# A change to a kernel

A Trainium2 kernel in raw Bass. Each change is traced through the code before it is run; then its result is given, and at the end why.

## The inputs

The reference program's inputs, by name, type and shape:

~~~text
x: float32 [8, 256, 256]
ctx_2048: float32 [8, 64, 256]
mask_BxS2_bk0: bool [8, 64]
L0_attn_A_factors: float32 [5, 2, 2]
L0_attn_W_b_rank: float32 [256, 64]
L0_attn_W_b_state: float32 [64, 32]
L0_attn_W_c_rank: float32 [32, 64]
L0_attn_W_c_model: float32 [64, 256]
L0_attn_D_vec: float32 [256]
L0_ffn_gate_w: float32 [1024, 256]
L0_ffn_gate_b: float32 [1024]
L0_ffn_val_w: float32 [1024, 256]
L0_ffn_val_b: float32 [1024]
L0_ffn_out_w: float32 [256, 1024]
L0_ffn_out_b: float32 [256]
L1_attn_W_in: float32 [256, 768]
L1_attn_b_in: float32 [768]
L1_attn_W_out: float32 [256, 256]
L1_attn_b_out: float32 [256]
L1_xattn_wq: float32 [256, 2048]
L1_xattn_wk: float32 [256, 512]
L1_xattn_wv: float32 [256, 512]
L1_xattn_wo: float32 [2048, 256]
L1_xattn_wk_ctx: float32 [256, 512]
L1_xattn_wv_ctx: float32 [256, 512]
L1_xattn_q_norm_w: float32 [128]
L1_xattn_k_norm_w: float32 [128]
L1_ffn_weight: float32 [256, 256]
L1_ffn_scale: float32 [256]
L1_ffn_expert_masks: float32 [32, 256, 256]
L1_ffn_router_w: float32 [32, 256]
~~~

## The kernel

This version passes the check below. Parts that the changes do not touch are left out, as marked.

~~~python
import numpy as np
import concourse.bass as bass
from concourse import mybir
from contextlib import ExitStack
B, S, D = 8, 256, 256
P = 128
J, C = S // P, D // P
T = 64
R, NS = 64, 32
LV = 5
HID = 1024
HC = HID // P
NH, DH = 16, 16
XH, XG, XD = 16, 4, 128
GH = XH // XG
# ... lines 16 to 18 left out
STARTS = ((0, 128, 256, 448), (0, 256, 512, 832))
# ... lines 20 to 27 left out
LN_EPS, RMS_EPS = 1e-5, 1e-6
# ... lines 29 to 31 left out
MIX, CROSS, FFN, SELF, HYBRID, MOE = range(6)
def decoder_kernel(nc, I, out, rows, results):
    F32, BF, U8, U32 = mybir.dt.float32, mybir.dt.bfloat16, mybir.dt.uint8, mybir.dt.uint32
    ALU, ACT, AX = mybir.AluOpType, mybir.ActivationFunctionType, mybir.AxisListType
    ds = bass.ds
    with ExitStack() as ctx:
        def sb(name, shape, dt=F32):
            return ctx.enter_context(nc.sbuf_tensor(name, shape, dt))
        def sem(name):
            return ctx.enter_context(nc.semaphore(name))
        X = sb("X", [P, B, J, D])
        ident = sb("ident", [P, P])
        identb = sb("identb", [P, P], BF)
        ones = sb("ones", [P, P])
        halves = sb("halves", [P, 16])
# ... lines 47 to 84 left out
        kw = sb("kw", [P, XD])
        kws = sb("kws", [P, XD])
        cosq = sb("cosq", [P, J, XD])
        sinq = sb("sinq", [P, J, XD])
        cosk = sb("cosk", [P, J, XD])
        sink = sb("sink", [P, J, XD])
# ... lines 91 to 106 left out
        small = sb("small", [P, 512])
        def cut(at, shape, dt=F32, src=arena):
            n = 1
            for s in shape:
                n *= s
            words = n if dt == F32 else n // 2
            v = src[:, at:at + words]
            if dt != F32:
                v = v.bitcast(dt)
            if len(shape) > 1:
                names = "abcd"[:len(shape)]
                v = v.rearrange(f"p ({' '.join(names)}) -> p {' '.join(names)}",
                                **dict(zip(names[1:], shape[1:])))
            return v
        PS = ctx.enter_context(nc.psum_tensor("PS", [P, 8, 512], F32))
        def bank(n, k=1):
# ... lines 123 to 133 left out
        s_x = sem("s_x")
# ... lines 135 to 156 left out
        d_pq, d_q, d_k2, d_s, d_mx, d_nm, d_e, d_t, d_pt, d_pv, d_r, d_o, d_ot, d_oc, d_y, d_yb = (
            sem(n) for n in ("d_pq", "d_q", "d_k2", "d_s", "d_mx", "d_nm", "d_e", "d_t", "d_pt",
                             "d_pv", "d_r", "d_o", "d_ot", "d_oc", "d_y", "d_yb"))
# ... lines 160 to 168 stand in the diff
            sem(n) for n in ("f_l", "f_lg", "f_m", "f_i", "f_if", "f_oh", "f_nm", "f_e", "f_row"))
        f_count, f_rank, f_base, f_tex = (sem(n) for n in ("f_count", "f_rank", "f_base", "f_tex"))
        f_tp, f_xh, f_r1, f_xm, f_xl, f_y, f_yo = (
# ... lines 172 to 180 left out
        def bc(ap, shape):
            return ap.broadcast_to(shape)
        def held(eng, s, value):
            eng.wait_ge(s, value)
            eng.sem_inc(s_held, 1)
# ... lines 186 to 201 left out
        def after(eng, s, value):
            if type(value) is not int or value > 0:
                eng.wait_ge(s, value)
# ... lines 205 to 208 left out
        ternaries = cut(0, (3 * C * HID,), BF, early)
        wstage = EW[:, :, :].rearrange("p e n -> p (e n)").bitcast(F32)[:, 0:3 * C * HID]
        spare = EW[:, :, :].rearrange("p e n -> p (e n)").bitcast(F32)
        mring = cut(0, (4, C * D), F32, spare); ering = cut(2048, (4, C * D), BF, spare)
        experts_dram = results.rearrange("(e p) d -> e p d", p=P).bitcast(BF)
        bSC = cut(5120, (J, T)); bP = cut(5248, (J, T)); bPT = cut(5376, (S,))
        junk = cut(0, (C * HID // B,))
        b_nm = small[:, 0:2]; b_sum = small[:, 2:4]; b_ri = small[:, 4:6]; b_rv = small[:, 6:8]
        cXQ = cut(0, (J, D)); cXB = cut(512, (J, D), BF); cXT = cut(768, (C, S), BF)
        cHG = cut(1024, (HID,)); cHS = cHG; cHV = cut(2048, (HID,)); cH = cut(3072, (HID,))
        cHR = cut(4096, (HID,)); cHQ = cut(5120, (HID,), BF); cHT = cut(5632, (HC, P), BF); cY = cut(0, (J, D), F32, early2)
        c_gx = small[:, 8:10]; c_rx = small[:, 10:12]; c_sx = small[:, 12:14]
        c_new = small[:, 14:18]; c_cur = small[:, 18:22]
        c_hm = small[:, 22:23]; c_rh = small[:, 23:24]; c_sh = small[:, 24:25]
        c_so = small[:, 26:28]
        dQ = cut(0, (2, S)); dK = cut(0, (NH, S), F32, early); dV = cut(512, (J, D))
        dSS = cut(1024, (2, 4, S)); dP = cut(3072, (2, 4, S)); dPT = cut(5120, (2, 8, P))
        dO = cut(7168, (J, D)); dOT = cut(7680, (C, S)); dY = dO
        d_max = small[:, 32:40].rearrange("p (a b) -> p a b", a=2)
        d_neg = small[:, 40:48].rearrange("p (a b) -> p a b", a=2)
        d_sum = small[:, 48:80]; d_ri = small[:, 80:112]
# ... lines 230 to 236 stand in the diff
        eVB = [flat_in[:, 0:512], cut(6912, (512,), F32, spare)]
        eVA = [flat_in[:, 512:1024], cut(7424, (512,), F32, spare)]
        eVC = [flat_in[:, 1024:1536], w_out[:, :, :].rearrange("p c n -> p (c n)")]
        eSQ = mask[:, :, :].rearrange("p b t -> p (b t)")
        eOT = cut(0, (XH, S), F32, early)
        e_ks = small[:, 112:124].rearrange("p (a b) -> p a b", a=3)
        e_kp = small[:, 124:136].rearrange("p (a b) -> p a b", a=3)
        e_rks = small[:, 136:148].rearrange("p (a b) -> p a b", a=3)
        e_q2 = small[:, 148:156].rearrange("p (a b) -> p a b", a=2)
        e_q3 = small[:, 156:160]
        e_rqs = small[:, 432:440].rearrange("p (a b) -> p a b", a=2)
        e_max = small[:, 164:168]
        e_neg = small[:, 168:176].rearrange("p (a b) -> p a b", a=2)
        e_sum = small[:, 176:184].rearrange("p (a b) -> p a b", a=2)
        e_inv = small[:, 184:188]
        sIN = cut(0, (RING, 2, D))
        sXH = cut(2048, (RING, 2, C * P), BF); sXM = cut(3072, (RING, 2, C * P), BF)
        sXL = cut(4096, (RING, 2, C * P), BF); sR = cut(5120, (RING, 2 * C * P))
        fOH = cut(7168, (TOK, NE), BF); fSLOT = cut(0, (TOK, NE))
        before = cut(7424, (P,), BF); onesb = cut(7488, (P,), BF)
        lower = cut(7552, (NE,)); upto = cut(7584, (NE,)); tilesB = cut(7616, (P,)); past = cut(7744, (TILES,))
        fLG = cut(7808, (J, NE)); fE = cut(7872, (J, NE)); fBASE = cut(7936, (NE,))
        zeros = cosT[:, :, :].rearrange("p j d -> p (j d)")
        sY = cut(0, (RING, QT, D), F32, early)[0:HT]
        fROW = cut(0, (TOK, D), F32, early2)
        fBACK = cut(0, (TOK, D))
        f_m8 = small[:, 192:208].rearrange("p (a b) -> p a b", a=2)
        f_i8 = small[:, 208:224].bitcast(U32).rearrange("p (a b) -> p a b", a=2)
        f_if_ = small[:, 224:226]; f_neg = small[:, 226:228]
        f_sm = small[:, 232:248]; f_w = small[:, 248:264]
        f_slot = small[:, 264:280]; f_slotu = small[:, 280:296].bitcast(U32)
        f_tiles = small[0:NE, 296:297]; f_incl = small[0:NE, 297:298]
        f_ex = small[0:1, 304:304 + TILES]; f_exu = small[0:1, 368:368 + TILES].bitcast(U32)
        mark = {}
        @block.vector
        def _(dve):
# ... lines 273 to 279 left out
            def ln_stats(phase, b):
# ... lines 281 to 283 left out
                else:
                    dve.wait_ge(s_x, n - B + 1)
# ... lines 286 to 296 left out
            def ln_apply(phase, b):
# ... lines 298 to 308 left out
                dve.tensor_reduce(c_gx, XN[:, :, :], AX.X, ALU.max, apply_absolute_value=True).then_inc(c_q, 1)
# ... lines 310 to 351 left out
            def mixer(b, nxt):
# ... lines 353 to 355 left out
                dve.tensor_tensor(batch(b), batch(b), bank(1).rearrange("p (j d) -> p j d", j=J), ALU.add)\
                    .then_inc(s_x, 1)
# ... lines 358 to 364 left out
            def clip(b, k):
# ... lines 366 to 369 left out
                dve.tensor_scalar(w, w, -1.0, MAGIC, ALU.max, ALU.add).then_inc(s_clip, 1)
            def read_out(b):
                dve.wait_ge(b_o2, b + 1)
                dve.tensor_tensor(batch(b), batch(b), bank(3).rearrange("p (j d) -> p j d", j=J), ALU.add)\
                    .then_inc(s_x, 1)
            def cross(b):
# ... lines 376 to 378 left out
                dve.scalar_tensor_tensor(bSC, PS[:, 1, 0:J * T].rearrange("p (j t) -> p j t", j=J),
                                         1.0 / 16, bc(mbias[:, ds(b, 1), :], [P, J, T]),
                                         ALU.mult, ALU.add).then_inc(b_c, 1)
                dve.wait_ge(b_c, b + 1)
                dve.tensor_reduce(b_nm, bSC, AX.X, ALU.max, negate=True).then_inc(b_m, 1)
# ... lines 384 to 391 left out
                dve.tensor_tensor(b_rv, b_ri, bc(valid[:, ds(b, 1)], [P, J]), ALU.mult).then_inc(b_v2, 1)
                dve.wait_ge(b_v2, b + 1)
                dve.tensor_tensor(bP, bP, bc(b_rv.unsqueeze(2), [P, J, T]), ALU.mult).then_inc(b_p, 1)
# ... lines 395 to 416 left out
            def step_size(b, j):
                u = J * b + j
                dve.wait_ge(c_h, u + 1)
                dve.tensor_reduce(c_hm, cH, AX.X, ALU.max, apply_absolute_value=True).then_inc(c_a, 1)
# ... lines 421 to 427 left out
            def narrow(b, j):
# ... lines 429 to 434 left out
                if j == J - 1:
                    last.then_inc(s_x, 1)
# ... lines 437 to 458 left out
            def self_keys(b, heads):
                dve.wait_ge(d_pq, b + 1)
                for h in heads:
                    last = dve.tensor_scalar(dK[:, h, :], PS[:, 5, 0:S], bqk[:, 2:3], hmask[:, h:h + 1],
                                             ALU.add, ALU.mult)
                if h == NH // 2 - 1:
                    last.then_inc(d_k1, 1)
            def self_values(b):
                dve.wait_ge(d_pv, 8 * b)
                dve.tensor_tensor(dV, bank(6).rearrange("p (j d) -> p j d", j=J),
                                  bc(b_v[:, :].unsqueeze(1), [P, J, D]), ALU.add).then_inc(d_vv, 1)
            def self_finish(b):
                dve.wait_ge(d_y, b + 1)
                dve.tensor_tensor(dY, bank(2).rearrange("p (j d) -> p j d", j=J),
                                  bc(b_o[:, :].unsqueeze(1), [P, J, D]), ALU.add).then_inc(d_yb, 1)
                dve.wait_ge(d_yb, b + 1)
                dve.tensor_tensor(batch(b), batch(b), dY, ALU.add).then_inc(s_x, 1)
            def square_key(b, k):
                n = P if k else T
                dve.wait_ge(e_sq, 3 * b + k + 1)
# ... lines 479 to 502 stand in the diff
                    n = (j + 1) * P
                    if i >= 2:
                        dve.wait_ge(d_e, u - 1)
                    held(dve, d_s, u + 1)
                    for hh in range(4):
                        last = dve.tensor_tensor_reduce(
                            dSS[:, i % 2, hh, 0:n], PS[:, 4 + 2 * (i % 2) + hh // 2, (hh % 2) * S:(hh % 2) * S + n],
                            causal[:, j, 0:n], 1.0, LOWEST, ALU.add, ALU.max, d_max[:, i % 2, hh:hh + 1])
# ... lines 511 to 542 left out
                dve.tensor_tensor(dO.rearrange("p j (h k) -> p (j h) k", k=DH),
                                  bank(3).rearrange("p (h k) -> p h k", k=DH),
                                  bc(d_ri.unsqueeze(2), [P, J * NH, DH]), ALU.mult).then_inc(d_o, 1)
# ... lines 546 to 550 left out
            const(dve.tensor_scalar(kw[:, :], kw[:, :], float(XD) ** 0.5, None, ALU.mult))
            const(dve.tensor_scalar(kws[:, :], kws[:, :], float(XD) ** 0.5, None, ALU.mult))
            for dst, tab, w in ((cosq, cosT, qw), (sinq, sinT, qws), (cosk, cosT, kw), (sink, sinT, kws)):
                const(dve.tensor_tensor(dst[:, :, :], tab[:, :, :], bc(w[:, :].unsqueeze(1), [P, J, XD]), ALU.mult),
                      "tables")
            over_batches(dve, SELF, self_attention)
            for k in range(3):
                square_key(0, k)
# ... lines 559 to 585 stand in the diff
            def masked_max(v, i, tiles):
                j = i // XG
                after(dve, e_nm, v)
                after(dve, e_t, v - 3)
                for t in tiles:
                    n = WIDTHS[j][t]
                    end = 288 + QB * (2 - t % 2)
                    held(dve, e_s, GH * v + t + 1)
                    dve.tensor_tensor_reduce(probs(i, t), PS[:, 3 + t % 2, 0:n], kmask[:, end - n:end],
                                             1.0, LOWEST, ALU.add, ALU.max, e_max[:, t:t + 1]).then_inc(e_mx, 1)
                if GH - 1 not in tiles:
                    return
                dve.wait_ge(e_mx, GH * v + GH)
                dve.tensor_scalar(e_neg[:, i % 2, :], e_max, -1.0, None, ALU.mult).then_inc(e_nm, 1)
            def normalise(v, i):
                dve.wait_ge(e_e, v + 1)
                dve.reciprocal(e_inv, e_sum[:, i % 2, :]).then_inc(e_ri, 1)
                dve.wait_ge(e_ri, v + 1)
                for t in range(GH):
                    last = dve.tensor_scalar(probs(i, t), probs(i, t), e_inv[:, t:t + 1], None, ALU.mult)
                last.then_inc(e_p, 1)
            def turned_probs(v, i):
                dve.wait_ge(e_t, v + 1)
                after(dve, e_pv, v)
                if i < XG:
# ... lines 611 to 614 left out
            def hybrid_finish(b, j):
                dve.wait_ge(e_y, J * b + j + 1)
                dve.tensor_tensor(tokens(b, j), tokens(b, j), PS[:, 2, 0:D], ALU.add)\
                    .then_inc(s_x if j else e_yf, 1)
            def hybrid(b, par, nxt):
                former = type(b) is not int or b > 0
                for i in range(8):
                    u = 8 * b + i
                    further = [i + k < 8 or nxt[0] == HYBRID for k in range(4)]
                    if i >= 2 or former:
                        turned_probs(u - 2, (i - 2) % 8)
# ... lines 626 to 633 stand in the diff
                        ln_apply(*nxt)
                    if 2 <= i <= 4 and nxt[0] == HYBRID:
                        square_key(nxt[1], i - 2)
                    if i == 4:
                        if nxt[0] == HYBRID:
# ... lines 639 to 642 left out
                    if i == 5 and nxt[0] == HYBRID:
                        turn_key(nxt[1], 2)
                    if i == 7:
# ... lines 646 to 657 stand in the diff
            for i in (6, 7):
                turned_probs(8 * B - 8 + i, i)
            hybrid_finish(B - 1, 1)
            ln_stats(MOE, 1)
            dve.wait_ge(s_x, MOE * B)
# ... lines 663 to 666 left out
            const(dve.tensor_tensor(upto[0:NE, :], lower[0:NE, :], ident[0:NE, 0:NE], ALU.add), "routing")
            def route(b):
# ... lines 669 to 676 left out
                held(dve, f_lg, b + 1)
# ... lines 678 to 702 left out
            const(dve.tensor_scalar(tilesB[0:NE, :], ones[0:NE, :], f_tiles, None, ALU.mult), "tiles")
# ... lines 704 to 723 left out
            def scale(k, n, u):
                after(dve, s_stored[k], 16 * n)
                dve.wait_ge(f_y, u + 1)
                dve.tensor_tensor(sY[:, k], bank(4 + 2 * (k % 2), 2)[0:HT, :].rearrange("p (t d) -> p t d", t=QT),
                                  bc(esc[0:HT, :].unsqueeze(1), [HT, QT, D]), ALU.mult).then_inc(f_yo, 1)
# ... lines 729 to 739 left out
            for b in range(B):
# ... lines 741 to 746 left out
                last.then_inc(s_x, 1)
        @block.sync
        def _(sp):
            sp.dma_start(X[:, :, :, :], I["x"].rearrange("b (j p) d -> p b j d", p=P)).then_inc(s_lx, 16)
# ... lines 751 to 797 left out
            sp.wait_ge(s_x, MOE * B)
# ... lines 799 to 813 left out
            with sp.Fori(0, B) as b:
                sp.wait_ge(s_x, MOE * B + b + 1)
                sp.dma_start(out[ds(b, 1)].rearrange("a (j p) d -> p (a j) d", p=P),
                             X[:, ds(b, 1), :, :].rearrange("p a j d -> p (a j) d")).then_inc(s_out, 16)
            sp.wait_ge(s_out, 16 * B)
        @block.gpsimd
        def _(pool):
            pool.memset(halves[:, :], -0.5).then_inc(s_pc, 1)
# ... lines 822 to 827 left out
            def rstds(phase, b):
                n = phase * B + b
                held(pool, s_mv, n + 1)
                pool.tensor_scalar(ve[:, :], mv[:, :, 1], LN_EPS, None, ALU.add).then_inc(s_ve, 1)
                pool.wait_ge(s_ve, n + 1)
                pool.tensor_tensor(rstd[:, :], ve[:, :], halves[:, 0:J], ALU.pow).then_inc(s_rs, 1)
# ... lines 834 to 846 left out
            def masked_experts(b, nxt):
                rstds(*nxt)
                for e in range(4):
                    pool.wait_ge(s_mld[e], 16 * b + 16)
                    after(pool, s_mkept[e], 16 * b)
# ... lines 852 to 859 left out
            def key_squares(b, k):
                n = P if k else T
# ... lines 862 to 898 stand in the diff
                pool.tensor_tensor(e_rqs[:, i % 2, :], e_q3, halves[:, 0:GH], ALU.pow).then_inc(e_rq, 1)
            def hybrid(b, par, nxt):
                more = nxt[0] == HYBRID
                for i in range(8):
                    u = 8 * b + i
# ... lines 904 to 911 stand in the diff
                    if i == 1 and more:
                        key_squares(nxt[1], 0)
# ... lines 914 to 934 stand in the diff
                rstds(MOE, b)
            pool.wait_ge(s_c, mark["slots"])
# ... lines 937 to 940 left out
            def low_parts(n):
                for k in range(RING):
                    u = RING * n + k
                    after(pool, f_y, u - RING + 1)
# ... lines 945 to 955 left out
        def _(act):
            def turned_copy(b, par, at):
                act.wait_ge(s_xtp, HYBRID * B + b + 1)
                src = bank(at).rearrange("p (c s) -> p c s", c=C)
                act.activation(eXT[:, par, :, T:T + S], src, ACT.Copy)
                act.activation(eXT[:, par, :, 0:T], src[:, :, S - T:S], ACT.Copy).then_inc(s_xt, 1)
            def xt_copy(nxt, used=(), at=0):
# ... lines 963 to 968 left out
                act.activation(dst, src, ACT.Copy).then_inc(s_xt, 1)
            act.wait_ge(s_pc, 4)
            xt_copy((MIX, 0))
            def mixer(b, nxt):
                xt_copy(nxt, [(a_mm, b + 1)])
                for k in range(3):
                    act.wait_ge(s_lw, 48)
                    act.wait_ge(s_abs, 3 * b + k)
                    act.activation(junk, wstage[:, ds(C * HID * k + C * HID // B * b, C * HID // B)], ACT.Abs,
                                   accum_out=wpart[:, k, ds(b, 1)]).then_inc(s_abs, 1)
            over_batches(act, MIX, mixer)
            def cross(b, nxt):
                def ready(k):
                    n = 3 * b + k
                    at = ds(C * HID * k + C * HID // B * b, C * HID // B)
# ... lines 984 to 988 left out
                for j in range(J):
                    last = act.activation(bP[:, j, :], bSC[:, j, :], ACT.Exp, bias=b_nm[:, j:j + 1],
                                          accum_out=b_sum[:, j:j + 1])
# ... lines 992 to 995 left out
                act.activation(bPT[0:T, :], PS[0:T, 2, 0:S], ACT.Copy).then_inc(b_tc, 1)
# ... lines 997 to 999 left out
            def turned(b, j):
# ... lines 1001 to 1003 left out
                act.activation(cHT.rearrange("p a b -> p (a b)"), bank(5).bitcast(BF), ACT.Copy).then_inc(c_ht, 1)
            def ffn(b, nxt):
                for j in range(J):
# ... lines 1007 to 1016 left out
                    act.activation(cHR, cH, ACT.Identity, bias=magic[:, 0:1], scale=c_sh).then_inc(c_hr, 1)
# ... lines 1018 to 1032 left out
            def self_finish(b):
                act.wait_ge(d_ot, b + 1)
                act.activation(dOT.rearrange("p c s -> p (c s)"), bank(1), ACT.Copy).then_inc(d_oc, 1)
            def raw_keys(b, k, at=2):
# ... lines 1037 to 1039 left out
                act.activation(eKR[0:n, k, :], PS[0:n, at, :], ACT.Copy).then_inc(e_kr, 1)
            def turned_keys(b, par, k, at=2):
# ... lines 1042 to 1044 left out
                act.activation(eKT[:, par, :, start:start + n],
                               PS[:, at, 0:XG * n].rearrange("p (g n) -> p g n", g=XG), ACT.Copy).then_inc(e_kc, 1)
# ... lines 1047 to 1050 left out
            def self_attention(b, nxt):
                def exps(i):
                    j, u = i // 4, 8 * b + i
                    n = (j + 1) * P
                    act.wait_ge(d_nm, u + 1)
                    if i >= 2:
                        act.wait_ge(d_t, u - 1)
                    for hh in range(4):
                        h = j * NH + 4 * (i % 4) + hh
                        last = act.activation(dP[:, i % 2, hh, 0:n], dSS[:, i % 2, hh, 0:n], ACT.Exp,
                                              bias=d_neg[:, i % 2, hh:hh + 1], scale=0.25,
                                              accum_out=d_sum[:, h:h + 1])
                    last.then_inc(d_e, 1)
# ... lines 1064 to 1066 left out
                for i in range(8):
                    if i + 1 < 8:
                        exps(i + 1)
                    if i % 2 == 0:
# ... lines 1071 to 1075 left out
                        act.activation(dPT[:, 0, :, :].rearrange("p a b -> p (a b)")[:, 0:n],
                                       bank(1, 2)[:, 0:n], ACT.Copy).then_inc(d_pt, 1)
# ... lines 1078 to 1086 left out
                    for k in range(3):
                        raw_keys(0, k, 4 + k)
            act.wait_ge(s_c, mark["bk_head"])
# ... lines 1090 to 1114 stand in the diff
                act.activation(ePT[:, 0:512], PS[:, 5, :], ACT.Copy).then_inc(e_pta, 1)
            def outputs(b, i):
                j, g = i // XG, i % XG
                act.wait_ge(e_pv, 8 * b + i + 1)
                if g == 0:
                    after(act, e_y, J * b + (j - 1))
                act.activation(eOT[:, GH * g:GH * g + GH, j * P:(j + 1) * P].rearrange("p h (t q) -> p h t q", t=4),
                               PS[:, 0, :].rearrange("p (t h q) -> p h t q", t=4, h=GH), ACT.Copy).then_inc(e_oc, 1)
            def values(b, par, k):
                act.wait_ge(e_v, 3 * b + k + 1)
                if k == 0:
                    act.activation(eVC[par][0:T, :], PS[0:T, 2, :], ACT.Copy)
                    act.activation(eVA[par][T:P, :], PS[T:P, 2, :], ACT.Copy).then_inc(e_vr, 1)
                elif k == 1:
                    act.activation(eVB[par], PS[:, 2, :], ACT.Copy).then_inc(e_vr, 1)
                else:
                    act.activation(eVA[par][0:T, :], PS[0:T, 2, :], ACT.Copy).then_inc(e_vr, 1)
            def hybrid(b, par, nxt):
                former = type(b) is not int or b > 0
                more = nxt[0] == HYBRID
                for i in range(8):
                    u = 8 * b + i
                    further = [i + k < 8 or more for k in range(4)]
# ... lines 1138 to 1149 left out
                    if i == 3 and more:
                        raw_keys(nxt[1], 2)
                    if i == 5 and more:
# ... lines 1153 to 1162 stand in the diff
                        outputs(b - 1, i + 6)
                    if i == 0:
                        values(b, par, 1)
                    if i == 1 and more:
                        raw_keys(nxt[1], 0)
                    if i == 2 and more:
                        raw_keys(nxt[1], 1)
                    if i == 5 and more:
# ... lines 1171 to 1182 stand in the diff
                turned_probs(8 * B - 8 + i)
                outputs(B - 1, i)
            def keep(b):
                act.wait_ge(s_xn, MOE * B + b + 1)
                act.activation(fROW[:, ds(J * b, J), :], XN[:, :, :], ACT.Copy).then_inc(f_row, 1)
            def route(b, nxt):
# ... lines 1189 to 1192 left out
                for j in range(J):
                    last = act.activation(fE[:, j, :], fLG[:, j, :], ACT.Exp, bias=f_neg[:, j:j + 1],
                                          accum_out=f_sm[:, ds(J * b + j, 1)])
# ... lines 1196 to 1203 left out
            def parts(n):
                for k in range(RING):
# ... lines 1206 to 1208 left out
                    act.activation(sXH[:, k].rearrange("p t n -> p (t n)"), bank(k), ACT.Copy).then_inc(f_xh, 1)
                    act.wait_ge(f_r1, u + 1)
                    act.activation(sXM[:, k].rearrange("p t n -> p (t n)"), sR[:, k, :], ACT.Copy).then_inc(f_xm, 1)
# ... lines 1212 to 1219 left out
        def _(pe):
            def product(dst, lhs, rhs, first=True, last=True):
                return pe.matmul(dst, lhs, rhs, start=first, stop=last)
            def xt_turn(phase, b, to=0):
# ... lines 1224 to 1226 left out
                for c in range(C):
                    for j in range(J):
                        at = c * S + j * P
# ... lines 1230 to 1244 left out
            def mixer(b, nxt):
                pe.wait_ge(s_xt, b + 1)
                pe.wait_ge(s_x, b)
# ... lines 1248 to 1264 left out
            def cross(b, nxt):
# ... lines 1266 to 1273 left out
                pe.wait_ge(s_x, CROSS * B + b)
# ... lines 1275 to 1278 left out
            pe.wait_ge(s_x, CROSS * B)
# ... lines 1280 to 1345 left out
            pe.wait_ge(s_x, FFN * B)
# ... lines 1347 to 1369 left out
            def keys(b, par, k, at=2):
                n = P if k else T
                if k:
                    pe.wait_ge(s_xt, HYBRID * B + b + 1)
# ... lines 1374 to 1385 left out
            def self_attention(b, nxt):
# ... lines 1387 to 1402 left out
                def turn(i):
# ... lines 1404 to 1408 left out
                    for hh in range(4):
                        for k in range(j + 1):
                            at = (hh * (j + 1) + k) * P
# ... lines 1412 to 1448 left out
            pe.wait_ge(s_x, SELF * B)
# ... lines 1450 to 1453 left out
            def project_out(b, j):
                pe.wait_ge(e_oc, 8 * b + XG * (j + 1))
# ... lines 1456 to 1458 left out
            def values(b, par, k):
# ... lines 1460 to 1462 left out
                    else:
                        last = product(PS[:, 2, :], eXT[:, par, c, k * P:(k + 1) * P], wv[:, c, :], c == 0, c == C - 1)
# ... lines 1465 to 1479 stand in the diff
                pe.wait_ge(e_qc, v + 1)
                for t in tiles:
                    after(pe, e_mx, GH * v + t - 1)
                    product(PS[:, 3 + t % 2, 0:WIDTHS[j][t]], eQT[:, t * P:(t + 1) * P],
                            eKT[:, par, g, 0:WIDTHS[j][t]]).then_inc(e_s, 1)
            def turn_probs(v, i):
                j = i // XG
                pe.wait_ge(e_p, v + 1)
                for t in range(GH):
                    at = STARTS[j][t]
                    for k in range((WIDTHS[j][t] + P - 1) // P):
                        n = min(P, WIDTHS[j][t] - k * P)
                        last = pe.transpose(PS[0:n, 5 + k, t * P:(t + 1) * P], eP[:, i % 4, at + k * P:at + k * P + n],
                                            ident[:, :])
                last.then_inc(e_t, 1)
            def outputs(v, i, par):
                j, g = i // XG, i % XG
                at = slice(g * XD, (g + 1) * XD)
                pe.wait_ge(e_pta, v + 1)
                after(pe, e_oc, v)
                product(PS[:, 0, :], eVA[par][:, at], ePT[:, 0:512], True, False)
                pe.wait_ge(e_ptd, v + 1)
                if j == 0:
                    product(PS[:, 0, 256:512], eVB[par][0:T, at], ePT[0:T, 768:1024], False, True).then_inc(e_pv, 1)
                    return
                product(PS[:, 0, :], eVB[par][:, at], ePT[:, 512:1024], False, False)
                product(PS[:, 0, 256:512], eVC[par][0:T, at], ePT[0:T, 1024:1280], False, True).then_inc(e_pv, 1)
            def hybrid(b, par, nxt):
                former = type(b) is not int or b > 0
                more = nxt[0] == HYBRID
                for i in range(8):
                    u = 8 * b + i
                    further = [i + k < 8 or more for k in range(4)]
# ... lines 1513 to 1515 left out
                    if i < 7:
                        pe.wait_ge(e_qc, u + 2)
# ... lines 1518 to 1550 left out
                    if further[1]:
                        scores(u + 1, (i + 1) % 8, pars[1], (2, 3))
                    if further[2]:
# ... lines 1554 to 1565 left out
                        if i == 4 and former:
                            pe.wait_ge(s_x, HYBRID * B + b)
                        if i == 5 and more:
                            pe.wait_ge(e_kc, 3 * b + 5)
                        if i == 6 and more:
# ... lines 1571 to 1577 stand in the diff
            raw_query(0, 0, 0)
            pe.wait_ge(e_kr, 3)
            for k in range(3):
# ... lines 1581 to 1592 stand in the diff
            outputs(8 * B - 1, 7, 1)
            pe.wait_ge(e_yf, B)
# ... lines 1595 to 1616 left out
            pe.wait_ge(s_c, mark["tiles"])
# ... lines 1618 to 1702 left out
~~~

## The check

Each version is built for the chip and then run in the instruction-level simulator with its race detector on. The run must end, and the outputs must be finite and agree with the reference within bounds. A version can fail by a data race, a semaphore race, a deadlock, NaN or inf, wrong values, a read of memory that it has not written, or a refusal by the build. The simulator fills memory that was never written with NaN and refuses most reads of bytes that still belong to an earlier tile.

## Change 1, to the kernel above

~~~diff
--- before.py
+++ after.py
@@ -160,9 +160,9 @@
         e_ct, e_k, e_v, e_vr = (sem(n) for n in ("e_ct", "e_k", "e_v", "e_vr"))
         e_kr, e_sq, e_ssq, e_ve, e_rk, e_ka, e_kb, e_kf, e_kt, e_kc = (
             sem(n) for n in ("e_kr", "e_sq", "e_ssq", "e_ve", "e_rk", "e_ka", "e_kb", "e_kf", "e_kt", "e_kc"))
-        e_q, e_qr, e_qs, e_qb, e_qa, e_qq, e_qv, e_rq, e_qf, e_qt, e_qc, e_s, e_mx, e_nm, e_e, e_ri, \
+        e_q, e_qs, e_qb, e_qa, e_qv, e_rq, e_qf, e_qt, e_qc, e_s, e_mx, e_nm, e_e, e_ri, \
             e_p, e_t, e_pta, e_ptd, e_pv, e_oc, e_y, e_yf = (
-                sem(n) for n in ("e_q", "e_qr", "e_qs", "e_qb", "e_qa", "e_qq", "e_qv", "e_rq",
+                sem(n) for n in ("e_q", "e_qs", "e_qb", "e_qa", "e_qv", "e_rq",
                                  "e_qf", "e_qt", "e_qc", "e_s", "e_mx", "e_nm", "e_e", "e_ri", "e_p",
                                  "e_t", "e_pta", "e_ptd", "e_pv", "e_oc", "e_y", "e_yf"))
         f_l, f_lg, f_m, f_i, f_if, f_oh, f_nm, f_e, f_row = (
@@ -230,7 +230,7 @@
         eKR = cut(0, (3, 512), F32, early2); eKB = cut(1536, (2, 512), F32, early2)
         eKF = cut(2560, (3, 512), F32, early2)
         eP = cut(0, (4, 1152)); ePT = cut(4608, (1280,))
-        eQR = cut(5888, (2, 512)); eQB = cut(6912, (512,)); eQA = cut(7424, (512,)); eQT = cut(7936, (512,))
+        eQA = cut(5888, (2, 512)); eQB = cut(6912, (2, 512)); eQT = cut(7936, (512,))
         eKT = cut(3072, (2, XG, KEYS), F32, spare)
         eXT = cut(5632, (2, C, T + S), F32, spare)
         flat_in = w_in[:, :, :].rearrange("p c n -> p (c n)")
@@ -479,24 +479,27 @@
                 dve.tensor_reduce(e_ks[0:n, k, :], eKF[0:n, k, :].rearrange("p (g d) -> p g d", g=XG),
                                   AX.X, ALU.add).then_inc(e_ssq, 1)
             def turn_key(b, k):
-                n = T if k == 0 else P
+                n = P if k else T
+                kr = eKR[0:n, k, :].rearrange("p (g d) -> p g d", g=XG)
+                kf = eKF[0:n, k, :].rearrange("p (g d) -> p g d", g=XG)
+                scale = bc(e_rks[0:n, k, :].unsqueeze(2), [n, XG, XD])
+                dve.wait_ge(e_ssq, 3 * b + k + 1)
+                if k == 0:
+                    dve.tensor_tensor(kf, kr, bc(kw[0:n, :].unsqueeze(1), [n, XG, XD]), ALU.mult).then_inc(e_ka, 1)
+                else:
+                    dve.tensor_tensor(kf, kr, bc(cosk[:, k - 1, :].unsqueeze(1), [n, XG, XD]), ALU.mult)
+                    halves_in = eKR[:, k, :].rearrange("p (g u v) -> p g u v", g=XG, u=2)
+                    halves_out = eKB[:, k - 1, :].rearrange("p (g u v) -> p g u v", g=XG, u=2)
+                    for h in range(2):
+                        last = dve.tensor_tensor(halves_out[:, :, h, :], halves_in[:, :, 1 - h, :],
+                                                 bc(sink[:, k - 1, 64 * h:64 * h + 64].unsqueeze(1), [P, XG, 64]),
+                                                 ALU.mult)
+                    last.then_inc(e_kb, 1)
+                    dve.wait_ge(e_kb, 2 * b + k)
+                    dve.tensor_tensor(eKF[:, k, :], eKF[:, k, :], eKB[:, k - 1, :], ALU.add).then_inc(e_ka, 1)
+                dve.wait_ge(e_ka, 3 * b + k + 1)
                 dve.wait_ge(e_rk, 3 * b + k + 1)
-                tab = cosk[:, k - 1, :] if k else kw[0:T, :]
-                for g in range(XG):
-                    at = slice(g * XD, (g + 1) * XD)
-                    last = dve.scalar_tensor_tensor(eKF[0:n, k, at], eKR[0:n, k, at], e_rks[0:n, k, g:g + 1],
-                                                    tab, ALU.mult, ALU.mult)
-                if k == 0:
-                    last.then_inc(e_kf, 1)
-                    return
-                last.then_inc(e_ka, 1)
-                dve.wait_ge(e_ka, 2 * b + k)
-                dve.wait_ge(e_kb, 2 * b + k)
-                for g in range(XG):
-                    at = slice(g * XD, (g + 1) * XD)
-                    last = dve.scalar_tensor_tensor(eKF[:, k, at], eKB[:, k - 1, at], e_rks[:, k, g:g + 1],
-                                                    eKF[:, k, at], ALU.mult, ALU.add)
-                last.then_inc(e_kf, 1)
+                dve.tensor_tensor(kf, kf, scale, ALU.mult).then_inc(e_kf, 1)
             def self_attention(b, nxt):
                 def masked_max(i):
                     j, u = i // 4, 8 * b + i
@@ -559,27 +562,26 @@
             for k in range(3):
                 turn_key(0, k)
             self_finish(B - 1)
-            def sum_squares(v, i):
-                dve.wait_ge(e_qs, v + 1)
-                after(dve, e_qv, v - 1)
-                dve.tensor_reduce(e_q2[:, i % 2, :], eSQ.rearrange("p (g d) -> p g d", g=GH), AX.X, ALU.add)\
-                    .then_inc(e_qq, 1)
-            def turn_query(v, i):
+            def rotate_query(v, i):
                 j = i // XG
+                dve.wait_ge(e_q, v + 1)
+                after(dve, e_qt, v - 1)
+                dve.tensor_tensor(eQA[:, i % 2, :].rearrange("p (g d) -> p g d", g=GH),
+                                  PS[:, 1, :].rearrange("p (g d) -> p g d", g=GH),
+                                  bc(cosq[:, j, :].unsqueeze(1), [P, GH, XD]), ALU.mult)
+                q = PS[:, 1, :].rearrange("p (g u v) -> p g u v", g=GH, u=2)
+                qb = eQB[:, i % 2, :].rearrange("p (g u v) -> p g u v", g=GH, u=2)
+                for h in range(2):
+                    last = dve.tensor_tensor(qb[:, :, h, :], q[:, :, 1 - h, :],
+                                             bc(sinq[:, j, 64 * h:64 * h + 64].unsqueeze(1), [P, GH, 64]), ALU.mult)
+                last.then_inc(e_qa, 1)
+            def finish_query(v, i):
+                dve.wait_ge(e_qa, v + 1)
+                dve.tensor_tensor(eQA[:, i % 2, :], eQA[:, i % 2, :], eQB[:, i % 2, :], ALU.add).then_inc(e_qb, 1)
+                dve.wait_ge(e_qb, v + 1)
                 dve.wait_ge(e_rq, v + 1)
-                after(dve, e_qt, v)
-                for h in range(GH):
-                    at = slice(h * XD, (h + 1) * XD)
-                    last = dve.scalar_tensor_tensor(eQA[:, at], eQR[:, i % 2, at], e_rqs[:, i % 2, h:h + 1],
-                                                    cosq[:, j, :], ALU.mult, ALU.mult)
-                last.then_inc(e_qa, 1)
-                dve.wait_ge(e_qa, v + 1)
-                dve.wait_ge(e_qb, v + 1)
-                for h in range(GH):
-                    at = slice(h * XD, (h + 1) * XD)
-                    last = dve.scalar_tensor_tensor(eQA[:, at], eQB[:, at], e_rqs[:, i % 2, h:h + 1],
-                                                    eQA[:, at], ALU.mult, ALU.add)
-                last.then_inc(e_qf, 1)
+                q = eQA[:, i % 2, :].rearrange("p (g d) -> p g d", g=GH)
+                dve.tensor_tensor(q, q, bc(e_rqs[:, i % 2, :].unsqueeze(2), [P, GH, XD]), ALU.mult).then_inc(e_qf, 1)
             def probs(i, t):
                 j = i // XG
                 return eP[:, i % 4, STARTS[j][t]:STARTS[j][t] + WIDTHS[j][t]]
@@ -626,8 +628,10 @@
                     if further[1]:
                         masked_max(u + 1, (i + 1) % 8, (0, 1))
                     if further[2]:
-                        turn_query(u + 2, (i + 2) % 8)
+                        finish_query(u + 2, (i + 2) % 8)
                     normalise(u, i)
+                    if further[3]:
+                        rotate_query(u + 3, (i + 3) % 8)
                     if i == 0:
                         ln_stats(*nxt)
                     if i == 1:
@@ -646,12 +650,10 @@
                         hybrid_finish(b, 0)
                     if further[1]:
                         masked_max(u + 1, (i + 1) % 8, (2, 3))
-                    if further[3]:
-                        sum_squares(u + 3, (i + 3) % 8)
-            for v in range(2):
-                sum_squares(v, v)
-                turn_query(v, v)
-            sum_squares(2, 0)
+            for v in range(3):
+                rotate_query(v, v)
+                if v < 2:
+                    finish_query(v, v)
             masked_max(0, 0, (0, 1))
             masked_max(0, 0, (2, 3))
             over_pairs(dve, hybrid)
@@ -862,37 +864,14 @@
                 pool.wait_ge(e_kr, 3 * b + k + 1)
                 after(pool, e_kt, 3 * b + k - 2)
                 pool.tensor_tensor(eKF[0:n, k, :], eKR[0:n, k, :], eKR[0:n, k, :], ALU.mult).then_inc(e_sq, 1)
-            def key_sines(b, k):
-                after(pool, e_kf, 3 * b + k - 2)
-                kr = eKR[:, k, :].rearrange("p (g u v) -> p g u v", g=XG, u=2)
-                kb = eKB[:, k - 1, :].rearrange("p (g u v) -> p g u v", g=XG, u=2)
-                for h in range(2):
-                    last = pool.tensor_tensor(kb[:, :, h, :], kr[:, :, 1 - h, :],
-                                              bc(sink[:, k - 1, 64 * h:64 * h + 64].unsqueeze(1), [P, XG, 64]),
-                                              ALU.mult)
-                last.then_inc(e_kb, 1)
             def key_scales(b, k):
                 n = P if k else T
                 held(pool, e_ssq, 3 * b + k + 1)
                 pool.tensor_scalar(e_kp[0:n, k, :], e_ks[0:n, k, :], RMS_EPS * XD, None, ALU.add).then_inc(e_ve, 1)
                 pool.wait_ge(e_ve, 3 * b + k + 1)
                 pool.tensor_tensor(e_rks[0:n, k, :], e_kp[0:n, k, :], halves[0:n, 0:XG], ALU.pow).then_inc(e_rk, 1)
-            def query_squares(v, i):
-                pool.wait_ge(e_qr, v + 1)
-                after(pool, e_qq, v)
-                pool.tensor_tensor(eSQ, eQR[:, i % 2, :], eQR[:, i % 2, :], ALU.mult).then_inc(e_qs, 1)
-            def query_sines(v, i):
-                j = i // XG
-                after(pool, e_qf, v)
-                q = eQR[:, i % 2, :].rearrange("p (g u v) -> p g u v", g=GH, u=2)
-                qb = eQB.rearrange("p (g u v) -> p g u v", g=GH, u=2)
-                for h in range(2):
-                    last = pool.tensor_tensor(qb[:, :, h, :], q[:, :, 1 - h, :],
-                                              bc(sinq[:, j, 64 * h:64 * h + 64].unsqueeze(1), [P, GH, 64]),
-                                              ALU.mult)
-                last.then_inc(e_qb, 1)
             def query_scales(v, i):
-                held(pool, e_qq, v + 1)
+                held(pool, e_qs, v + 1)
                 pool.tensor_scalar(e_q3, e_q2[:, i % 2, :], RMS_EPS * XD, None, ALU.add).then_inc(e_qv, 1)
                 pool.wait_ge(e_qv, v + 1)
                 after(pool, e_qf, v - 1)
@@ -904,8 +883,6 @@
                     if i == 4 and more:
                         key_scales(nxt[1], 2)
                     if i + 3 < 8 or more:
-                        query_squares(u + 3, (i + 3) % 8)
-                        query_sines(u + 3, (i + 3) % 8)
                         query_scales(u + 3, (i + 3) % 8)
                     if i == 0:
                         rstds(*nxt)
@@ -914,21 +891,14 @@
                     if i == 2 and more:
                         key_scales(nxt[1], 0)
                         key_squares(nxt[1], 1)
-                        key_sines(nxt[1], 1)
                     if i == 3 and more:
                         key_scales(nxt[1], 1)
                         key_squares(nxt[1], 2)
-                        key_sines(nxt[1], 2)
             for k in range(3):
                 key_squares(0, k)
             for k in range(3):
-                if k:
-                    key_sines(0, k)
                 key_scales(0, k)
-            pool.wait_ge(s_x, HYBRID * B)
             for v in range(3):
-                query_squares(v, v)
-                query_sines(v, v)
                 query_scales(v, v)
             over_pairs(pool, hybrid)
             with pool.Fori(1, B) as b:
@@ -1090,25 +1060,28 @@
             self_queries(0)
             over_batches(act, SELF, self_attention)
             self_finish(B - 1)
-            def raw_query(v, i):
+            def query_squares(v, i):
                 act.wait_ge(e_q, v + 1)
-                after(act, e_qf, v - 1)
-                act.activation(eQR[:, i % 2, :], PS[:, 1, :], ACT.Copy).then_inc(e_qr, 1)
+                after(act, e_qs, v)
+                after(act, e_qv, v - 1)
+                for h in range(GH):
+                    last = act.activation(eSQ[:, h * XD:(h + 1) * XD], PS[:, 1, h * XD:(h + 1) * XD], ACT.Square,
+                                          accum_out=e_q2[:, i % 2, h:h + 1])
+                last.then_inc(e_qs, 1)
             def turned_query(v):
                 act.wait_ge(e_qt, v + 1)
                 after(act, e_s, GH * v)
                 act.activation(eQT.rearrange("p (t h q) -> p h t q", t=4, h=GH),
                                PS[:, 2, :].rearrange("p (h t q) -> p h t q", t=4, h=GH), ACT.Copy).then_inc(e_qc, 1)
-            def exps(v, i, tiles):
+            def exps(v, i):
                 j = i // XG
                 act.wait_ge(e_nm, v + 1)
                 after(act, e_p, v - 1)
-                for t in tiles:
+                for t in range(GH):
                     tile = eP[:, i % 4, STARTS[j][t]:STARTS[j][t] + WIDTHS[j][t]]
                     last = act.activation(tile, tile, ACT.Exp, bias=e_neg[:, i % 2, t:t + 1],
                                           accum_out=e_sum[:, i % 2, t:t + 1])
-                if GH - 1 in tiles:
-                    last.then_inc(e_e, 1)
+                last.then_inc(e_e, 1)
             def turned_probs(v):
                 act.wait_ge(e_t, v + 1)
                 after(act, e_pv, v)
@@ -1153,10 +1126,9 @@
                         turned_keys(nxt[1], 1 - par, 0)
                     if i == 6 and more:
                         turned_keys(nxt[1], 1 - par, 2)
-                    exps(u, i, (0, 1))
+                    exps(u, i)
                     if further[3]:
-                        raw_query(u + 3, (i + 3) % 8)
-                    exps(u, i, (2, 3))
+                        query_squares(u + 3, (i + 3) % 8)
                     if i >= 2:
                         outputs(b, i - 2)
                     elif former:
@@ -1171,12 +1143,12 @@
                         turned_keys(nxt[1], 1 - par, 1)
                     if further[2]:
                         turned_query(u + 2)
-            raw_query(0, 0)
+            query_squares(0, 0)
             for k in range(3):
                 turned_keys(0, 0, k, 4 + k)
-            raw_query(1, 1)
+            query_squares(1, 1)
             turned_query(0)
-            raw_query(2, 2)
+            query_squares(2, 2)
             turned_query(1)
             over_pairs(act, hybrid)
             for i in (6, 7):
@@ -1465,15 +1437,16 @@
                 last.then_inc(e_v, 1)
             def raw_query(v, i, par):
                 j, g = i // XG, i % XG
-                after(pe, e_qr, v)
+                after(pe, e_qs, v)
+                after(pe, e_qa, v)
                 for c in range(C):
                     last = product(PS[:, 1, :], eXT[:, par, c, T + j * P:T + (j + 1) * P],
                                    wq[:, c, 512 * g:512 * g + 512], c == 0, c == C - 1)
                 last.then_inc(e_q, 1)
-            def turn_query(v):
+            def turn_query(v, i):
                 pe.wait_ge(e_qf, v + 1)
                 for h in range(GH):
-                    last = pe.transpose(PS[:, 2, h * P:(h + 1) * P], eQA[:, h * XD:(h + 1) * XD], ident[:, :])
+                    last = pe.transpose(PS[:, 2, h * P:(h + 1) * P], eQA[:, i % 2, h * XD:(h + 1) * XD], ident[:, :])
                 last.then_inc(e_qt, 1)
             def scores(v, i, par, tiles):
                 j, g = i // XG, i % XG
@@ -1571,7 +1544,7 @@
                             pe.wait_ge(e_kc, 3 * b + 6)
                         if i == 7:
                             pe.wait_ge(e_yf, b + 1)
-                        turn_query(u + 2)
+                        turn_query(u + 2, (i + 2) % 8)
                     if i >= 1 or former:
                         turn_probs(u - 1, (i - 1) % 8)
             pe.wait_ge(d_oc, B)
@@ -1581,12 +1554,12 @@
                 turn_keys(0, k, 4 + k)
             raw_query(1, 1, 0)
             pe.wait_ge(s_x, HYBRID * B)
-            turn_query(0)
+            turn_query(0, 0)
             pe.wait_ge(e_kc, 3)
             scores(0, 0, 0, (0, 1))
             raw_query(2, 2, 0)
             scores(0, 0, 0, (2, 3))
-            turn_query(1)
+            turn_query(1, 1)
             over_pairs(pe, hybrid)
             outputs(8 * B - 2, 6, 1)
             turn_probs(8 * B - 1, 7)
~~~

### Trace

1. Hunks in order.
- Semaphores: `e_qr` and `e_qq` go.
- Arena: `eQR` and the single `eQB`, `eQA` become `eQA` (2,512) at 5888 and `eQB` (2,512) at 6912; `eQT` stays at 7936.
- `turn_key`: cosine and sine products and the scaling are all on Vector; `e_ka` now rises 3 per batch, `e_kb` 2.
- `sum_squares`/`turn_query` on Vector become `rotate_query` (reads PSUM bank 1) and `finish_query`.
- Vector `hybrid` and its prologue are re-ordered.
- GpSimd loses `key_sines`, `query_squares`, `query_sines` and the wait on `s_x`; `query_scales` waits on `e_qs`.
- ScalarE: `raw_query` becomes `query_squares` (bank 1 to `eSQ`, sums to `e_q2`); `exps` is whole.
- TensorE: `raw_query` waits on `e_qs` and `e_qa`; the transpose reads `eQA[:, i % 2]`.

2. Space. `eQA` ends at 5888+1024 = 6912, `eQB` at 7936, and `eQT` at 8448 as before. No overlap and no growth.

3. Keys, batch 0. For k=0 the wait is `e_ssq` 1, then the product increments `e_ka` to 1, awaited as 3*0+0+1. For k=1 two sine products raise `e_kb` to 1, awaited as 2*0+1; the add raises `e_ka` to 2, awaited as 2. For k=2: `e_kb` 2, `e_ka` 3. In batch 7, k=2: `e_kb` 16, `e_ka` 24. All agree, and one engine makes these increments in program order.

4. Does the product overwrite `eKF` while the squares are still being summed? The squares are read by `square_key`, which increments `e_ssq`, and `dve.wait_ge(e_ssq, 3 * b + k + 1)` stands first. The next batch's GpSimd squares wait on `e_kt` 3b+k-2, the transposes that read `eKF[k]` one batch earlier. `eKB` is read by the add, whose `e_ka` is awaited before anything later. The read-after-write hazards of the Vector engine, where the Trainium skill says the drain gives no safety, each have a semaphore wait. The final scaling waits on `e_rk`. `raw_keys`' waits are left out; `e_kf` still comes 3 per batch and after every read of `eKR`.

5. Query buffers, v=0 to 3. `rotate_query(0)` waits `e_q` 1, writes `eQA[0]`, `eQB[0]`, `e_qa` 1. `finish_query(0)` waits `e_qa` 1, adds, `e_qb` 1, waits it and `e_rq` 1, scales in place, `e_qf` 1. `rotate_query(2)` reuses slot 0 after `e_qt` 1, the transposes of query 0. `rotate_query(3)` waits `e_qt` 2. At v=63 it waits `e_qt` 62, query 61, slot 1. Slots are safe, and `e_qt` also implies that `eQB` was read.

6. Sums. `query_squares(2)` writes `e_q2[:, 0]` after `e_qv` 1, GpSimd's read of query 0, and `eSQ` after `e_qs` 2. GpSimd waits `e_qs` v+1 before reading. `e_rqs` slot v%2 is rewritten after `e_qf` v-1, so query v-2 has used it. The four accumulators are distinct columns of `e_q2`, all written before `last.then_inc(e_qs, 1)`.

7. First use of the arena without GpSimd's `s_x` wait. `eQA[0]` lies on `dPT`, `eQB[0]` on `dPT` and `dY`, `eQB[1]` on `dY` and `dOT`. Vector writes them after `self_finish(B - 1)`, which waited `d_y` 8, so the product that reads `dOT` is done. `dPT` feeds `dO` and so precedes `d_oc` 8, awaited before `raw_query(0, 0, 0)`. `dY` is last read by Vector itself, earlier in its queue. `eSQ` is the mask buffer; its printed alias has no other user here, and its original readers are in left-out lines of earlier phases.

8. Bank 1 written again. `raw_query(1)` waits `e_qs` 1 and `e_qa` 1, so both readers of query 0 are finished before TensorE overwrites. At v=63 both counts are 63. Sound for write against read.

9. Bank 1 read twice. `query_squares` and `rotate_query` both start from `e_q` v+1, and no line orders one against the other. The Trainium skill's PSUM page says that a ScalarE read and a VectorE read of one bank and quadrant in the same cycle collide on the chip. Can they meet? In the prologue ScalarE reads query 0 as soon as `e_q` is 1 while Vector may still be in `turn_key`; for v=1 both are released by the same `e_q` 2 if neither is behind. An overlap is possible. As memory accesses they are two reads, and neither changes a value. Whether the check counts a read against a read is not shown by any printed line. This stays open as the main risk.

10. Deadlock, prologue. TensorE: query 0, `e_kr` 3, key turns (need `e_kf`), query 1 (needs `e_qa` 1). Vector: keys, `self_finish`, `rotate_query(0)`, `finish_query(0)` (needs `e_rq` 1). GpSimd: key scales, then `query_scales(0)`, which needs ScalarE's `e_qs` 1, given before its key copies. `d_y` 8 cannot depend on anything after `raw_query(0, 0, 0)`, since no such product is in the printed prologue. Then `rotate_query(1)` needs `e_q` 2, and `rotate_query(2)` needs `e_q` 3 and `e_qt` 1; TensorE gives `turn_query(0, 0)` before `raw_query(2, 2, 0)`, with the score waits met by ScalarE. `scores(0, 0, 0, (2, 3))` needs `e_mx` 1 and 2, which Vector gives after `rotate_query(2)`, and query 2 is issued before those scores. No cycle.

11. Deadlock, middle trip i. Vector does maxima (0,1) of u+1, `finish_query(u+2)`, `normalise(u)`, `rotate_query(u+3)`. Finish needs `e_rq` of u+2, from the previous trip. Rotate needs `e_q` u+4 and `e_qt` u+2, the latter from `turn_query(u+1)` in the previous trip. TensorE's call of `raw_query` in `hybrid` is in left-out lines.

12. The sharp trip is i=7: TensorE waits `e_yf` b+1 before `turn_query(u + 2, ...)`, while Vector's `hybrid_finish(b, 0)` now follows `rotate_query(u+3)`. A cycle would need `raw_query(u+3)` after that turn. The prologue sets query 2 between the two score pairs, before `turn_query(1, 1)`; in the loop the unseen call is not guessed, and nothing printed shows the cycle. At the last trip `further[3]` is false for i≥5 without a successor, so no extra wait arises; GpSimd and ScalarE stop likewise.

13. Operands. Each Vector product takes one PSUM input and one SBUF table, which is allowed; outputs are SBUF fp32. ScalarE reads PSUM and writes SBUF. GpSimd no longer needs query data and touches no PSUM. Broadcast shapes [P,4,128] and [P,4,64] match.

14. Values. Cosine and swapped sine halves use the same tables; scaling after the sum instead of before is the same formula. Sum of squares of 128 values per head matches the old reduction. Only rounding moves.

15. Weighing. No write is left unordered, counts agree, and no cycle shows. The riskiest new access is Vector's read of bank 1 in `rotate_query`; `after(pe, e_qa, v)` closes it against the next write, leaving only the read beside ScalarE's read. The forecast is a pass, with a bank conflict as the leading alternative.

Verdict before the run: it passes the check (chance of passing: 66 in 100).

### Result

The version failed with a data race.

~~~text
PsumBankConflict: PSUM bank conflict (core 0): DVE READ(PS) and the earlier Activation READ(PS) both use PSUM bank 1, partitions 0-31, and nothing orders them: the earlier instruction is Activation instruction #554 and engine DVE is only synchronized with Activation instructions through #550.
Prior Instruction I-4780 : ACT Activation out=[dt.float32@mask_set+384:[[512, 128], [1, 128]], dt.float32@small_set+151:[[512, 128], [1, 1]]] in=[dt.float32@PS_set+896:[[4096, 128], [1, 128]], 0, 1, 0] func=ActivationFunctionType.Square  update:S[e_qs]++1
Current Instruction I-1168 : DVE TensorTensor wait:S[e_q]>=1 out=[dt.float32@arena_set+5888:[[8448, 128], [1, 512]]] in=[dt.float32@PS_set+512:[[4096, 128], [1, 512]], dt.float32@cosq_set:[[256, 128], [0, 4], [1, 128]]] op=AluOpType.mult 
~~~

## Trying a fix

Step 9 found this. Activation #554 is head 3 of `query_squares(0, 0)` (`PS_set+896`); the DVE read at `PS_set+512` is the first product in `rotate_query`, released by `e_q` 1 alone. A repair must order the two readers; waiting on `e_qs` in `rotate_query` does so for every query.

~~~diff
--- before.py
+++ after.py
@@ -565,5 +565,5 @@
             def rotate_query(v, i):
                 j = i // XG
-                dve.wait_ge(e_q, v + 1)
+                dve.wait_ge(e_qs, v + 1)
                 after(dve, e_qt, v - 1)
                 dve.tensor_tensor(eQA[:, i % 2, :].rearrange("p (g d) -> p g d", g=GH),
~~~

`e_qs` v+1 follows ScalarE's four reads and implies `e_q` v+1; `raw_query` already waits for both readers. Deadlock is the new risk: in a trip, `normalise(u)` already needs `exps(u, i)`, directly before `query_squares(u + 3)`, and prologue squares 1 and 2 need only keys and query 0 turned, which Vector supplied earlier. The counts agree. A second fault hidden behind the stop, likely around left-out waits, is the main doubt; a pass is favoured. Chance of passing: 85 in 100.

The patched version failed with a data race.

~~~text
RaceCondition: Single-core race (core 0)
WRITE(arena) without proper synchronization with prior op READ(arena) which is DVE instruction #1305, but this WRITE is only synchronized with DVE instructions through #1304.
Prior Instruction I-1166 : DVE TensorTensor wait:S[d_yb]>=8 out=[dt.float32@X_set+3584:[[4096, 128], [1, 512]]] in=[dt.float32@X_set+3584:[[4096, 128], [1, 512]], dt.float32@arena_set+7168:[[8448, 128], [1, 512]]] op=AluOpType.add  update:S[s_x]++1
Current Instruction I-1169 : DVE TensorTensor out=[dt.float32@arena_set+6912:[[8448, 128], [128, 4], [1, 64]]] in=[dt.float32@PS_set+576:[[4096, 128], [128, 4], [1, 64]], dt.float32@sinq_set:[[256, 128], [0, 4], [1, 64]]] op=AluOpType.mult 
~~~

### A second try, on top of the first

The bank conflict is gone, and a fault that it hid now shows. DVE #1305 is the add of `self_finish(B - 1)`, reading `dY` at words 7168 to 7680. The first sine product of `rotate_query(0, 0)` writes `eQB` at 6912 to 7424. Step 7 trusted queue order, but the `d_yb` wait covers DVE only through #1304. The change moved this write from GpSimd and dropped its `s_x` wait; Vector must wait for that add's `s_x`, 32. The same slip sits in `query_scales`: `e_q3` is rewritten while the preceding `pow` may still read it. Formerly `e_qq` v+1 followed Vector's wait on `e_rq` v; `e_qs` does not. A wait on `e_rq` v restores that.

~~~diff
--- before.py
+++ after.py
@@ -563,4 +563,5 @@
                 turn_key(0, k)
             self_finish(B - 1)
+            dve.wait_ge(s_x, HYBRID * B)
             def rotate_query(v, i):
                 j = i // XG
@@ -872,4 +873,5 @@
                 pool.tensor_tensor(e_rks[0:n, k, :], e_kp[0:n, k, :], halves[0:n, 0:XG], ALU.pow).then_inc(e_rk, 1)
             def query_scales(v, i):
+                after(pool, e_rq, v)
                 held(pool, e_qs, v + 1)
                 pool.tensor_scalar(e_q3, e_q2[:, i % 2, :], RMS_EPS * XD, None, ALU.add).then_inc(e_qv, 1)
~~~

Vector waits for its own add, whose increment brings `s_x` to 32, so the read of `dY` ends before either `eQB` slot is written. GpSimd waits for its own earlier `pow`; at v=0 no wait is made. Both counts come from instructions already issued on the waiting engine, so no cycle arises. Later `eQB` reuse is covered by `e_qb`, and `eQA` reuse by `e_qt`. The doubt is another lost ordering in left-out lines; a pass is more likely. Chance of passing: 80 in 100.

The patched version passed the check.

The run confirms the bank 1 order and the `s_x` wait; the patched version was not run on a chip. It gives up the overlap of the two bank 1 reads. `after(pe, e_qs, v)` is now implied by `e_qa`. The `e_q3` wait was never tested alone. "need only keys and query 0 turned" is false: square 2 also needs `e_qa` 2, from `rotate_query(1, 1)`, still earlier on Vector.

## Why change 1 failed

Two engines on one PSUM bank and quadrant need an order, reads included, by the message and the Trainium skill's PSUM page. In the old kernel only ScalarE's `raw_query` copy read the query there; the squares and sines read `eQR` in SBUF.

The second rule, as the check applies it: a compute instruction's write over bytes that an earlier compute instruction of the same engine reads needs a wait or an explicit drain that covers that read; a place later in the queue did not satisfy the check. Whether a chip would go wrong on this second pair is not shown here. GpSimd's `s_x` wait had protected these words.

On a chip, the PSUM page measured ScalarE-read with VectorE-read on one bank and quadrant raising `PSUM_COLLISION` with mostly wrong data when the streams overlap. This kernel on a chip: not run. Nothing prevents the overlap, so harm is possible there, not just an objection by the checker.

The trace in hindsight. Step 9 found the pair and the page's rule and kept it as "the main risk", but discounted it: "As memory accesses they are two reads, and neither changes a value." The page it cites says that such readers collide. Step 15 then let "No write is left unordered" decide; as it says itself, `after(pe, e_qa, v)` orders only the next write.

"No write is left unordered" was false. Step 7 looked at the right words and noticed the dropped wait, but accepted that `dY` is read "earlier in its queue". Step 4 had looked for a semaphore wait for each of the Vector engine's own read-after-write hazards; step 7 did not ask for one for this write after a read, and the second run failed on it.

Step 6 checks `e_q2` and `e_rqs` but leaves out `e_q3`, whose order the second try restored without a run that tests it alone. Step 13's "Each Vector product takes one PSUM input" is true only of the query's cosine and sine products; those of `turn_key` read two SBUF operands. The cycle that step 12 feared did not occur: the patched version ran to the end.

To carry over. When a change lets a second engine access a PSUM bank and quadrant directly, check that semaphores order the two engines' accesses; a shared wait on the producer does not, and an unordered read beside a read counts too. When it moves a write to another engine, check that what its old waits ordered is still ordered, even against that engine's own earlier reads.
